# A change to a kernel

A Trainium2 kernel in raw Bass. Each change is traced through the code before it is run; then its result is given, and at the end why.

## The inputs

From the reference program:

~~~python
kernel_name = 'mk_adj_ffn_d2_adj_r2_3c74ca'
~~~

The reference program's inputs, by name, type and shape:

~~~text
x: float32 [128, 64, 128]
adj: int32 [128, 64, 64]
nodemask: float32 [128, 64]
L0_gnn_weight: float32 [3, 128, 128]
L0_gnn_w_ih: float32 [384, 128]
L0_gnn_w_hh: float32 [384, 128]
L0_gnn_b_ih: float32 [384]
L0_gnn_b_hh: float32 [384]
L0_ffn_Wg: float32 [8, 128]
L0_ffn_bg: float32 [8]
L0_ffn_W1: float32 [8, 512, 128]
L0_ffn_b1: float32 [8, 512]
L0_ffn_W2: float32 [8, 128, 512]
L0_ffn_b2: float32 [8, 128]
L1_gnn_W_fwd: float32 [128, 128]
L1_gnn_W_bwd: float32 [128, 128]
L1_gnn_W_loop: float32 [128, 128]
L1_gnn_Wg_fwd: float32 [128, 128]
L1_gnn_Wg_bwd: float32 [128, 128]
L1_gnn_Wg_loop: float32 [128, 128]
L1_gnn_b_fwd: float32 [39, 128]
L1_gnn_b_bwd: float32 [39, 128]
L1_gnn_b_loop: float32 [1, 128]
L1_gnn_bg_fwd: float32 [39, 128]
L1_gnn_bg_bwd: float32 [39, 128]
L1_gnn_bg_loop: float32 [1, 128]
L1_ffn_Wr: float32 [128, 8]
L1_ffn_br: float32 [8]
L1_ffn_ln_g: float32 [8, 128]
L1_ffn_ln_b: float32 [8, 128]
L1_ffn_W1: float32 [8, 128, 512]
L1_ffn_b1: float32 [8, 512]
L1_ffn_W2: float32 [8, 512, 128]
L1_ffn_b2: float32 [8, 128]
~~~

## The kernel

This version passes the check below. Parts that the changes do not touch are left out, as marked.

~~~python
import math
from contextlib import ExitStack
import concourse.bass as bass
from concourse import mybir
F32 = mybir.dt.float32
F16 = mybir.dt.float16
I32 = mybir.dt.int32
ALU = mybir.AluOpType
ACT = mybir.ActivationFunctionType
AX_X = mybir.AxisListType.X
P = 128
NODES = 64
E = 8
HID = 512
CH = HID // P
LAYERS = 3
QUAD = 4
GT = 4
# ... lines 19 to 28 left out
PS = AS * WS
# ... lines 30 to 33 left out
def wait_from(eng, sem, value):
    if not isinstance(value, int) or value > 0:
        eng.wait_ge(sem, value)
# ... lines 37 to 40 left out
def program(nc, ins, out):
    TOK = ins["x"].shape[0] * NODES
    NT = TOK // P
    NG = NT // GT
# ... lines 45 to 51 left out
    with ExitStack() as ctx:
        def sb(name, shape, dt, c=ctx):
            return c.enter_context(nc.sbuf_tensor(name, shape, dt))
# ... lines 55 to 60 left out
        X = sb("X", [P, NT, P], F32)
        ADJ = sb("ADJ", [P, NT, NODES], I32)
        MASK = sb("MASK", [P, NT, P], F16)
# ... lines 64 to 67 left out
        ROWS = ROWS32[:, :, :].bitcast(F16)
        ident = sb("ident", [P, P], F16)
        identf = sb("identf", [P, P], F32)
        before = sb("before", [P, P], F16)
# ... lines 72 to 76 left out
        WHH = sb("WHH", [P, 2, 3 * P], F16)
        WIH = sb("WIH", [P, LAYERS, 2, 3 * P], F16)
# ... lines 79 to 87 left out
        WREL = sb("WREL", [P, 3, 2, 2 * P], F16)
        WGATE = sb("WGATE", [P, 2, 2, E], F16)
        VT = sb("VT", [P, 112], F32)
# ... lines 91 to 93 left out
        S = sb("S", [P, NT, E], F32)
# ... lines 95 to 149 left out
def setup(nc, block, keep, over, ins, k):
    X, ADJ, MASK = k["X"], k["ADJ"], k["MASK"]
    banks, VT, NT, NBLK = k["banks"], k["VT"], k["NT"], k["NBLK"]
    ident, identf = k["ident"], k["identf"]
    with ExitStack() as ctx:
        def sb(name, shape, dt):
            return ctx.enter_context(nc.sbuf_tensor(name, shape, dt))
        def sem(name):
            return keep.enter_context(nc.semaphore(name))
# ... lines 159 to 175 left out
        def _(sp):
# ... lines 177 to 200 left out
            sp.dma_start(X[:, :, :], k["x_v"]).then_inc(x_loaded, 16)
# ... lines 202 to 256 left out
        def _(dve):
# ... lines 258 to 262 left out
            def split(hi, lo, src, scale):
                link(dve.tensor_scalar(hi, src, scale, None, ALU.mult))
                dve.scalar_tensor_tensor(out=lo, in0=src, scalar=scale, in1=hi, op0=ALU.mult, op1=ALU.subtract)
# ... lines 266 to 278 left out
            dve.tensor_scalar(k["gru_b"][:, 3:4], VT[:, k["C_HH"] + 2:k["C_HH"] + 3], PS, None, ALU.mult)
            link(dve.tensor_copy(k["gru_b"][:, 2:3], VT[:, k["C_IH"] + 2:k["C_IH"] + 3]))
            dve.tensor_scalar(k["gru_b"][:, 4:5], k["gru_b"][:, 1:2], -1.0, None, ALU.mult)
            split(k["WGATE"][:, 0, 0, :], k["WGATE"][:, 0, 1, :], VT[:, k["C_WG"]:k["C_WG"] + E], WS)
            split(k["WHH"][:, 0, :], k["WHH"][:, 1, :], flat(ST[:, 3:6, :]), WS)
            for l in range(LAYERS):
                dve.wait_ge(small_ps, 14 + l)
                dve.tensor_copy(prod[:, l, :], banks[l][:, 0:3 * P]).then_inc(small_sb, 1)
            dve.wait_ge(small_sb, 7)
            for l in range(LAYERS):
                split(k["WIH"][:, l, 0, :], k["WIH"][:, l, 1, :], prod[:, l, :], WS)
            for n in range(3):
                dve.wait_ge(small_ps, 17 + n)
                link(dve.tensor_copy(prod[:, 3 + n, P:2 * P], banks[n][:, 0:P]))
                link(dve.tensor_copy(prod[:, 3 + n, 0:P], banks[n][:, P:2 * P]))
                split(k["WREL"][:, n, 0, :], k["WREL"][:, n, 1, :], prod[:, 3 + n, 0:2 * P], WS)
            dve.wait_ge(adj_loaded, 16)
            dve.wait_ge(mask_zero, 1)
            rows = k["revidx"][:, :].rearrange("p (e o) -> p e o", o=1).to_broadcast([P, E, E])
            cols = k["revidx"][:, :].rearrange("p (o e) -> p o e", o=1).to_broadcast([P, E, E])
            dve.tensor_tensor(k["upto"][:, :, :], cols, rows, ALU.is_ge)
            for h in range(2):
                part = slice(h * NODES, (h + 1) * NODES)
                dve.tensor_scalar(MASK[part, :, part], ADJ[part, :, :], 0, None, ALU.not_equal)
def tile_of(buf, t):
    return flat(buf[:, bass.ds(t, 1), :])
def tiles_of(buf, t, n):
    return buf[:, bass.ds(t, n), :]
def passes(pe, out, lhs, rhs, start, stop):
    pe.matmul(out, lhs(0), rhs(0), start=start, stop=False, skip_group_check=True)
    pe.matmul(out, lhs(0), rhs(1), start=False, stop=False, skip_group_check=True)
    return pe.matmul(out, lhs(1), rhs(0), start=False, stop=stop, skip_group_check=True)
def part_norm(dve, k, x_of, st, mv, sems, n, var=None):
    stats_done, aggr_done, var_done = sems[0:3]
    dve.memset(k["hold"][:, :], 0.0)
    for q in range(GT):
        i = dve.bn_stats(st[:, q, :], x_of(q))
    i.then_inc(stats_done, 1)
    dve.wait_ge(stats_done, n)
    dve.memset(k["hold"][:, :], 0.0)
    for q in range(GT):
        i = dve.bn_aggr(mv[:, q, :], st[:, q, :])
    i.then_inc(aggr_done, 1)
    dve.wait_ge(aggr_done, n)
    dve.tensor_scalar(mv[:, :, 1] if var is None else var, mv[:, :, 1], EPS, None, ALU.add).then_inc(var_done, 1)
def root(pool, k, mv, rstd, sems, n, var=None):
    pool.wait_ge(sems[2], n)
    pool.tensor_tensor(rstd[:, :], mv[:, :, 1] if var is None else var, k["mhalf"][:, 0:GT], ALU.pow).then_inc(sems[3], 1)
def finish_norm(dve, x_of, out_of, mv, rstd, sems, n):
    dve.wait_ge(sems[3], n)
    for q in range(GT):
        i = dve.tensor_scalar(out_of(q), x_of(q), mv[:, q, 0:1], rstd[:, q:q + 1], ALU.subtract, ALU.mult)
    i.then_inc(sems[4], 1)
def lo_part(dve, out, src, hi):
    return dve.scalar_tensor_tensor(out=out, in0=src, scalar=AS, in1=hi, op0=ALU.mult, op1=ALU.subtract)
def staggered(eng, n, ring, stages):
    deepest = max(d for d, _ in stages)
    first = -(-(deepest + ring) // ring)
    def step(s, j):
        for d, do in stages:
            if not isinstance(s, int) or 0 <= s - d < n:
                do(s - d, (j - d) % ring)
    for s in range(min(first * ring, n + deepest)):
        step(s, s % ring)
    if first < n // ring:
        with eng.Fori(first, n // ring) as i:
            for j in range(ring):
                step(ring * i + j, j)
    for s in range(max(first, n // ring) * ring, n + deepest):
        step(s, s % ring)
def first_norm(nc, block, keep, over, ins, k):
    X, ROWS, NG, ident, banks = k["X"], k["ROWS"], k["NG"], k["ident"], k["banks"]
    W = (k["W1"], k["W2"])
    PARTS, WIDE = 4, E * HID // 4
    with ExitStack() as ctx:
        def sb(name, shape):
            return [ctx.enter_context(nc.sbuf_tensor(f"n_{name}{p}", shape, F32)) for p in range(2)]
        def sem(name):
            return keep.enter_context(nc.semaphore("n_" + name))
        norm, st, mv, rstd = sb("norm", [P, GT, P]), sb("st", [P, GT, 6]), sb("mv", [P, GT, 2]), sb("rstd", [P, GT])
# ... lines 359 to 364 stand in the diff
        piece = lambda buf, i: buf[:, i % PARTS * WIDE:(i % PARTS + 1) * WIDE]
        @block.sync
        def _(sp):
            sp.dma_start(stage[0][:, :].rearrange("p (n d) -> p n d", d=P),
                         ins["L0_ffn_W1"].rearrange("e (c p) d -> p (e c) d", p=P)).then_inc(loaded[0], 16)
            sp.dma_start(stage[1][:, :].rearrange("p (e h) -> p e h", e=E),
                         ins["L0_ffn_W2"].rearrange("e d h -> d e h")).then_inc(loaded[1], 16)
        @block.vector
        def _(dve):
# ... lines 374 to 381 stand in the diff
                lo_part(dve, rows[:, :, P:2 * P], norm[p][:, :, :], rows[:, :, 0:P]).then_inc(lo, 1)
            def fine(i):
                dve.wait_ge(w_hi, i + 1)
                dve.scalar_tensor_tensor(out=piece(SPL[:, 1, :], i), in0=piece(stage[i // PARTS], i), scalar=WS,
                                         in1=piece(SPL[:, 0, :], i), op0=ALU.mult, op1=ALU.subtract).then_inc(w_lo, 1)
            for s in range(NG + 2):
                if s < NG:
                    stats(s, s % 2)
                if 0 <= s - 2:
                    los(s - 2, s % 2)
                if 0 <= s - 1 < NG:
                    norms(s - 1, (s - 1) % 2)
                if 0 <= s - 6 < 2 * PARTS:
                    fine(s - 6)
# ... lines 396 to 402 stand in the diff
                wait_from(act, w_ps, 2 * (i - PARTS) + 2)
                act.activation(piece(SPL[:, 0, :], i), piece(stage[i // PARTS], i), ACT.Copy, scale=WS).then_inc(w_hi, 1)
            def turned(i):
                for s in range(2):
                    act.wait_ge(w_ps, 2 * i + s + 1)
                    act.activation(piece(W[i // PARTS][:, s, :], i), banks[(2 * i + s) % 8][:, :].bitcast(F16),
                                   ACT.Copy).then_inc(w_sb, 1)
            for g in range(NG):
                his(g, g % 2)
                if 0 <= g - 4 < 2 * PARTS:
                    coarse(g - 4)
                if 0 <= g - 6 < 2 * PARTS:
                    turned(g - 6)
        @block.tensor
        def _(pe):
            for i in range(2 * PARTS):
                for s in range(2):
                    pe.wait_ge((w_hi, w_lo)[s], i + 1)
                    wait_from(pe, w_sb, 2 * i + s - 7)
                    for n in range(8):
                        t = pe.transpose(banks[(2 * i + s) % 8][:, n * 64:(n + 1) * 64].bitcast(F16),
                                         piece(SPL[:, s, :], i)[:, n * P:(n + 1) * P], ident[:, :])
                    t.then_inc(w_ps, 1)
        @block.gpsimd
        def _(pool):
            staggered(pool, NG, 2, [(0, lambda g, p: root(pool, k, mv[p], rstd[p], lns, g + 1))])
class Route:
    def __init__(self, nc, ctx, keep, k, tag, T, room=None):
        def sb(name, shape, dt=F32):
            return ctx.enter_context(nc.sbuf_tensor(tag + "_" + name, shape, dt))
        def sem(name):
            return keep.enter_context(nc.semaphore(tag + "_" + name))
        wide = sb("wide", [P, 6 * T * E]) if room is None else room
        part = lambda a, n: wide[:, a * T * E:(a + n) * T * E]
        pair = lambda a: part(a, 2).rearrange("p (c t e) -> p c t e", c=2, e=E)
        single = lambda a: part(a, 1).rearrange("p (t e) -> p t e", e=E)
        self.tmp, self.hot = pair(0), pair(2)
        self.rest, self.slot = single(4), single(5)
        self.top = [sb(f"top{c}", [P, T]) for c in range(2)]
        self.second, self.gap = sb("second", [P, T]), sb("gap", [P, T])
        self.row = sb("row", [P, 2, T])
        self.both = sb("both", [P, T, E], F16)
        self.chain, self.picked, self.gapped, self.ranked, self.weighed, self.placed = (
            sem(n) for n in ("chain", "picked", "gapped", "ranked", "weighed", "placed"))
        self.links = 0
def tag_of(k, t0, n, word):
    return k["ROWS32"][:, t0:t0 + n, P + word:P + word + 1].bitcast(F32)
def by_tile(a, T):
    return a.rearrange("p (t o) -> p t o", o=1).to_broadcast([P, T, E])
def by_expert(a, T):
    return a.rearrange("p (o e) -> p o e", o=1).to_broadcast([P, T, E])
def linked(dve, R):
    def link(i):
        R.links += 1
        i.then_inc(R.chain, 1)
        dve.wait_ge(R.chain, R.links)
    return link
def first_choice(dve, k, R, t0, T):
    link = linked(dve, R)
    S, revidx = tiles_of(k["S"], t0, T), by_expert(k["revidx"][:, :], T)
    tmp, hot, rest = R.tmp[:, 0, 0:T, :], R.hot[:, 0, 0:T, :], R.rest[:, 0:T, :]
    who = tag_of(k, t0, T, 3)
    link(dve.tensor_reduce(R.top[0][:, 0:T], S, AX_X, ALU.max))
    link(dve.tensor_tensor(tmp, S, by_tile(R.top[0][:, 0:T], T), ALU.is_equal))
    link(dve.tensor_tensor(tmp, tmp, revidx, ALU.mult))
    link(dve.tensor_reduce(who, tmp, AX_X, ALU.max))
    link(dve.tensor_tensor(hot, revidx, who.to_broadcast([P, T, E]), ALU.is_equal))
    link(dve.scalar_tensor_tensor(out=rest, in0=hot, scalar=-BIG, in1=S, op0=ALU.mult, op1=ALU.add))
    link(dve.tensor_reduce(R.top[1][:, 0:T], rest, AX_X, ALU.max))
    dve.tensor_tensor(R.gap[:, 0:T], R.top[0][:, 0:T], R.top[1][:, 0:T], ALU.subtract).then_inc(R.gapped, 1)
def second_choice(dve, k, R, T):
    link = linked(dve, R)
    revidx = by_expert(k["revidx"][:, :], T)
    tmp, hot, rest = R.tmp[:, 1, 0:T, :], R.hot[:, 1, 0:T, :], R.rest[:, 0:T, :]
    link(dve.tensor_tensor(tmp, rest, by_tile(R.top[1][:, 0:T], T), ALU.is_equal))
    link(dve.tensor_tensor(tmp, tmp, revidx, ALU.mult))
    link(dve.tensor_reduce(R.second[:, 0:T], tmp, AX_X, ALU.max))
    link(dve.tensor_tensor(hot, revidx, by_tile(R.second[:, 0:T], T), ALU.is_equal))
    dve.tensor_tensor(R.both[:, 0:T, :], R.hot[:, 0, 0:T, :], hot, ALU.add).then_inc(R.picked, 1)
def weigh(act, k, R, b, t0, T):
    act.wait_ge(R.gapped, b + 1)
    act.activation(k["prob"][:, t0:t0 + T], R.gap[:, 0:T], ACT.Sigmoid, scale=1 / PS)
    act.activation(tag_of(k, t0, T, 1), R.gap[:, 0:T].rearrange("p (t o) -> p t o", o=1), ACT.Sigmoid, scale=-1 / PS)\
# ... lines 486 to 516 left out
        def sb(name, shape):
            return ctx.enter_context(nc.sbuf_tensor(tag + "_" + name, shape, F32))
# ... lines 519 to 608 left out
def gated_graph(nc, block, keep, over, ins, k, sent):
    X, MASK, ROWS, WHH, WIH, ADJ, S = (k[n] for n in ("X", "MASK", "ROWS", "WHH", "WIH", "ADJ", "S"))
# ... lines 611 to 618 left out
    with ExitStack() as ctx:
        def sb(name, shape, dt):
            return ctx.enter_context(nc.sbuf_tensor(name, shape, dt))
        def sem(name):
            return keep.enter_context(nc.semaphore("a_" + name))
# ... lines 624 to 626 left out
        R, Z, Y = ([sb(f"a_{n}{j}", [P, GW], F32) for j in two] for n in ("R", "Z", "Y"))
# ... lines 628 to 630 left out
        norm = [sb(f"a_norm{j}", [P, GT, P], F32) for j in two]
        xT = [sb(f"a_xT{j}", [P, 2, GW], F16) for j in two]
        st, mv = ([sb(f"a_{n}{j}", [P, GT, w], F32) for j in two] for n, w in (("st", 6), ("mv", 2)))
        rstd = [sb(f"a_rstd{j}", [P, GT], F32) for j in two]
# ... lines 635 to 644 left out
        lns = [sem(n) for n in ("stats", "aggr", "var", "rstd", "norm")]
# ... lines 646 to 671 left out
        def _(sp):
# ... lines 673 to 681 left out
            def turn(g):
                sp.wait_ge(s_lo, g + 1)
                wait_from(sp, s_ps, g - 1)
                for q in range(GT):
                    sp.dma_start_transpose(xT[g % 2][:, :, q * P:(q + 1) * P], tile_of(ROWS, GT * g + q)[:, 0:2 * P])\
# ... lines 687 to 703 left out
        def _(pe):
# ... lines 705 to 710 left out
            def aggregate(m, it, l, p):
# ... lines 712 to 714 left out
                for q in range(GT):
                    t = GT * (QUAD * it + p) + q
                    for s in range(2):
                        h = tok[p][:, s, q, :] if l else tile_of(ROWS, t)[:, s * P:(s + 1) * P]
                        i = pe.matmul(AG[:, q * P:(q + 1) * P], h, tile_of(MASK, t),
# ... lines 720 to 729 left out
            def start(g):
                wait_from(pe, begun, g)
                for q in range(GT):
                    for s in range(2):
                        i = pe.matmul(TR[:, q * P:(q + 1) * P], tile_of(ROWS, GT * g + q)[:, s * P:(s + 1) * P],
# ... lines 735 to 746 left out
            def late_turn(p):
# ... lines 748 to 750 left out
                for s in range(2):
                    for q in range(GT):
                        i = pe.transpose(TRh[:, s, q * P:(q + 1) * P],
                                         tile_of(ROWS, GT * g + q)[:, s * P:(s + 1) * P], ident[:, :])
# ... lines 755 to 838 left out
        def _(act):
# ... lines 840 to 851 left out
            def reset(n):
                act.wait_ge(r_ps, n + 1)
                act.activation(R[n % 2][:, :], BR[:, :], ACT.Sigmoid, bias=gru_b[:, 0:1], scale=1 / PS)\
                    .then_inc(r_sb, 1)
            def counter(n):
                act.wait_ge(z_ps, n + 1)
                act.activation(Y[n % 2][:, :], BZ[:, :], ACT.Sigmoid, bias=gru_b[:, 4:5], scale=-1 / PS)\
                    .then_inc(y_sb, 1)
            def update(n):
                act.activation(Z[n % 2][:, :], BZ[:, :], ACT.Sigmoid, bias=gru_b[:, 1:2], scale=1 / PS)\
                    .then_inc(z_sb, 1)
            def new(n):
                act.wait_ge(t2, n + 1)
                act.activation(TT[n % 2][:, :], TT[n % 2][:, :], ACT.Tanh, bias=gru_b[:, 2:3], scale=1 / PS)\
# ... lines 866 to 870 left out
            def his(g):
                act.wait_ge(lns[4], g + 1)
                act.activation(tiles_of(ROWS, GT * g, GT)[:, :, 0:P], norm[g % 2][:, :, :], ACT.Copy, scale=AS)\
# ... lines 874 to 883 left out
            def parts(m):
                for i in pieces_at(m):
# ... lines 886 to 888 left out
                    act.activation(cut[i % 2][:, 0, :], raw[i % 4], ACT.Copy, scale=gain[:, i:i + 1] if i < E else WS)\
# ... lines 890 to 927 left out
        def _(dve):
# ... lines 929 to 931 left out
            def end(g):
                xg = flat(tiles_of(X, GT * g, GT))
# ... lines 934 to 966 left out
            def stats(g):
                dve.wait_ge(x_new, g + 1)
                part_norm(dve, k, lambda q: tile_of(X, GT * g + q), st[g % 2], mv[g % 2], lns, g + 1)
            def norms(g):
                wait_from(dve, s_lo, g - 1)
                finish_norm(dve, lambda q: tile_of(X, GT * g + q), lambda q: norm[g % 2][:, q, :], mv[g % 2],
                            rstd[g % 2], lns, g + 1)
            def los(g):
                dve.wait_ge(s_hi, g + 1)
                rows = tiles_of(ROWS, GT * g, GT)
                lo_part(dve, rows[:, :, P:2 * P], norm[g % 2][:, :, :], rows[:, :, 0:P]).then_inc(s_lo, 1)
# ... lines 978 to 1083 left out
        def _(pool):
            def norm_root(g):
                root(pool, k, mv[g % 2], rstd[g % 2], lns, g + 1)
# ... lines 1087 to 1110 left out
def experts(nc, block, keep, over, k, tag, func, b1_col, b2_col, m, sent, first):
# ... lines 1112 to 1117 left out
    with ExitStack() as ctx:
        def sb(name, shape, dt):
            return ctx.enter_context(nc.sbuf_tensor("e" + tag + name, shape, dt))
        def sem(name):
            return keep.enter_context(nc.semaphore("e" + tag + name))
# ... lines 1123 to 1271 left out
        def _(act):
            def step(b, j, i, v):
                pieces = [(owner_of(act, at), cols) for at, cols in parts(b)]
                wait_from(act, yT_ps, b - RING + 1)
                def hidden(c):
                    act.wait_ge(h_ps, 4 * b + c + 1)
                    wait_from(act, h_lo, 4 * b + c - 3)
                    for e, cols in pieces:
                        t = act.activation(hf[c][:, cols], HB[c][:, cols], func,
                                           bias=VT[:, bass.ds(e * CH + b1_col + c, 1)], scale=1 / PS)
                    t.then_inc(h_f32, 1)
                def hi(c):
                    act.wait_ge(h_f32, 4 * b + c + 1)
                    act.activation(hs[j][:, 0, c, :], hf[c][:, :], ACT.Copy, scale=AS).then_inc(h_hi, 1)
# ... lines 1286 to 1292 left out
        def _(dve):
            def lo(b, j, c):
# ... lines 1295 to 1328 left out
            for c in range(CH):
                lo(0, 0, c)
            late_table(dve, k, B, listed)
            def step(b, j, i, v):
# ... lines 1333 to 1338 left out
                for c in range(CH):
                    if not last(b):
                        lo(b + 1, (j + 1) % RING, c)
# ... lines 1342 to 1350 left out
def mix(dve, k, G, t0, sem_half, sem_full, n):
    xg = flat(tiles_of(k["X"], t0, GT))
# ... lines 1353 to 1369 left out
def relational(nc, block, keep, over, ins, k, sent):
    X, MASK, ADJ, ROWS, WREL, WGATE, S = (k[n] for n in ("X", "MASK", "ADJ", "ROWS", "WREL", "WGATE", "S"))
    ident, banks, NG, NT = k["ident"], k["banks"], k["NG"], k["NT"]
    with ExitStack() as ctx:
        def sb(name, shape, dt):
            return ctx.enter_context(nc.sbuf_tensor("c_" + name, shape, dt))
        def sem(name):
            return keep.enter_context(nc.semaphore("c_" + name))
# ... lines 1378 to 1387 left out
        st, mv = ([[sb(f"{n}{a}{p}", [P, GT, w], F32) for p in two] for a in range(2)] for n, w in (("st", 6), ("mv", 2)))
        var = [sb(f"var{p}", [P, 3 * GT], F32) for p in two]
        rstd = [sb(f"rs{j}", [P, 3 * GT], F32) for j in range(4)]
# ... lines 1391 to 1416 left out
        (rv_set, rows_packed, g_zero, g_clip, g_ps, g_at, g_hg_ps, g_hg, g_bias, g_sum, g_sig, g_val, g_hi, g_ops,
         g_used) = (sem("g_" + n) for n in ("rv", "packed", "zero", "clip", "ps", "at", "hgps", "hg", "bias", "sum",
# ... lines 1419 to 1424 left out
        xs_of = lambda g: (lambda q: tile_of(X, GT * g + q))
# ... lines 1426 to 1433 left out
        def _(pool):
# ... lines 1435 to 1437 left out
            def roots(s):
                lo, hi = 0 if s < NG else GT, 3 * GT if 3 <= s < NG + 3 else GT
# ... lines 1440 to 1443 left out
                if lo < hi:
                    pool.tensor_tensor(rstd[s % 4][:, lo:hi], var[s % 2][:, lo:hi], k["mhalf"][:, lo:hi], ALU.pow)\
# ... lines 1446 to 1475 left out
        def _(pe):
# ... lines 1477 to 1498 left out
            def neighbours(g, p):
                pe.wait_ge(v_lo, g + 1)
                wait_from(pe, rel_sb, g - 1)
                for q in range(GT):
                    for s in range(2):
                        i = pe.matmul(RL[p][:, q * P:(q + 1) * P], tile_of(MASK, GT * g + q), vs[:, s, q, :],
# ... lines 1505 to 1529 left out
            def turn_b(g):
                pe.wait_ge(lo_c, g + 1)
                wait_from(pe, b_sb, g)
                for s in range(2):
                    for q in range(GT):
                        i = pe.transpose(TBh[:, s, q * P:(q + 1) * P],
                                         tile_of(ROWS, GT * g + q)[:, s * P:(s + 1) * P], ident[:, :])
# ... lines 1537 to 1560 left out
        def _(act):
            def relu(g, p):
                act.wait_ge(rel_ps, g + 1)
                wait_from(act, x_rel, g)
                act.activation(flat(rl[:, :, :]), RL[p][:, :], ACT.Relu, scale=1 / WS).then_inc(rel_sb, 1)
            def sig(g, p):
                for v in two:
                    act.wait_ge(v_ps, 2 * g + v + 1)
                    act.activation(sg[p][:, 2 * v:2 * v + 2, :], Vv[v][:, :, 1, :], ACT.Sigmoid, scale=1 / PS)\
                        .then_inc(sg_sb, 1)
            def normed(out, g, scale, shift):
                for q in range(GT):
                    i = act.activation(out[:, q, :], tile_of(X, GT * g + q), ACT.Identity, bias=shift[:, q:q + 1],
                                       scale=scale[:, q:q + 1])
                return i
            def norms_a(g, p):
                act.wait_ge(shifted_a, g + 1)
                normed(norm_a[p], g, rstd[g % 4], shift_a[p]).then_inc(norm_as, 1)
                act.wait_ge(norm_as, g + 1)
                act.activation(flat(tok_a[p][:, 0, :, :]), flat(norm_a[p][:, :, :]), ACT.Copy, scale=AS)\
                    .then_inc(hi_a, 1)
            def norms_c(g, p):
                act.wait_ge(shifted_c, g + 1)
                normed(norm_c, g, rstd[(g + 3) % 4][:, GT:2 * GT], shift_c[p]).then_inc(norm_cs, 1)
                act.wait_ge(norm_cs, g + 1)
                act.activation(tiles_of(ROWS, GT * g, GT)[:, :, 0:P], norm_c[:, :, :], ACT.Copy, scale=AS)\
# ... lines 1587 to 1626 left out
        def _(dve):
            def moments(g, st, mv, stats_done, aggr_done):
# ... lines 1629 to 1634 left out
                for q in range(GT):
                    i = dve.bn_aggr(mv[:, q, :], st[:, q, :])
                i.then_inc(aggr_done, 1)
                dve.wait_ge(aggr_done, g + 1)
            def mixture(g, p):
                dve.wait_ge(gathered[p], 16 * (g - p) + 32)
                mix(dve, k, G[p], GT * g, half, full, g + 1)
                moments(g, st[0][p], mv[0][p], stats_a, aggr_a)
                dve.tensor_scalar(var[p][:, 0:GT], mv[0][p][:, :, 1], EPS, None, ALU.add).then_inc(var_a, 1)
            def shifts_a(g, p):
                dve.wait_ge(rooted, g + 1)
                dve.scalar_tensor_tensor(out=shift_a[p][:, :], in0=mv[0][p][:, :, 0], scalar=-1.0,
                                         in1=rstd[g % 4][:, 0:GT], op0=ALU.mult, op1=ALU.mult).then_inc(shifted_a, 1)
            def shifts_c(g, p):
                once, twice = rstd[(g + 3) % 4][:, 2 * GT:], rstd[(g + 3) % 4][:, GT:2 * GT]
                dve.wait_ge(rooted, g + 4)
                dve.tensor_tensor(back_c[:, :], var[1 - p][:, GT:2 * GT], twice, ALU.mult).then_inc(spread_c, 1)
                dve.scalar_tensor_tensor(out=shift_c[p][:, :], in0=mv[1][p][:, :, 0], scalar=-1.0,
# ... lines 1653 to 1661 left out
            def sums(g, p):
                xg = flat(tiles_of(X, GT * g, GT))
# ... lines 1664 to 1666 left out
                moments(g, st[1][p], mv[1][p], stats_c, aggr_c)
                v = mv[1][p][:, :, 1]
# ... lines 1669 to 1719 left out
            def scores(g):
                dve.wait_ge(score_ps, g + 1)
                sg4 = tiles_of(S, GT * g, GT)
                dve.tensor_tensor(sg4, SC[:, 0:GT * E].rearrange("p (q e) -> p q e", e=E),
                                  rstd[(g + 3) % 4][:, 2 * GT:].rearrange("p (q o) -> p q o", o=1).to_broadcast([P, GT, E]),
# ... lines 1725 to 1764 left out
def combine(nc, k):
    NG, X = k["NG"], k["X"]
    RG = 4
    with ExitStack() as ctx:
        def sem(name):
            return ctx.enter_context(nc.semaphore("d_" + name))
# ... lines 1771 to 1789 left out
        def _(act):
            def group(g):
                act.wait_ge(full, g + 1)
                act.dma_start(k["out_v"][:, bass.ds(GT * g, GT), :], tiles_of(X, GT * g, GT)).then_inc(stored, 16)
# ... lines 1794 to 1814 left out
~~~

## The check

Each version is built for the chip and then run in the instruction-level simulator with its race detector on. The run must end, and the outputs must be finite and agree with the reference within bounds. A version can fail by a data race, a semaphore race, a deadlock, NaN or inf, wrong values, a read of memory that it has not written, or a refusal by the build. The simulator fills memory that was never written with NaN and refuses most reads of bytes that still belong to an earlier tile. The race detector takes semaphore waits and drains, with what follows from them, as order. Queue order serves between TensorE's matmuls and transposes, except in the row-tile case below; on another engine it does not order a compute instruction's write after an earlier compute instruction's read, whatever the distance. It also counts as data races, when nothing orders them, two engines on one PSUM bank and 32-partition quadrant, reads included; two matmuls from different row tiles of one tiling mode into one bank and quadrant; and two Pool instructions in which different Q7 cores both read or both write the same 16 partitions, the cores being counted from each operand's start partition. A wait on an engine's compute instruction covers its earlier compute instructions. Most reads of SBUF or PSUM bytes last written under another tensor's name are refused, padding included.

## Change 1, to the kernel above

~~~diff
--- before.py
+++ after.py
@@ -359,6 +359,8 @@
         stage = sb("stage", [P, E * HID])
         SPL = ctx.enter_context(nc.sbuf_tensor("n_split", [P, 2, E * HID], F16))
         lns = [sem(n) for n in ("stats", "aggr", "var", "rstd", "norm")]
+        shift = sb("shift", [P, GT])
+        shifted, act_norm = sem("shifted"), sem("act_norm")
         hi, lo = sem("hi"), sem("lo")
         loaded = [sem(f"loaded{m}") for m in range(2)]
         w_hi, w_lo, w_ps, w_sb = (sem(n) for n in ("w_hi", "w_lo", "w_ps", "w_sb"))
@@ -374,8 +376,14 @@
             def stats(g, p):
                 part_norm(dve, k, lambda q: tile_of(X, GT * g + q), st[p], mv[p], lns, g + 1)
             def norms(g, p):
+                if p:
+                    dve.wait_ge(lns[3], g + 1)
+                    dve.scalar_tensor_tensor(out=shift[p][:, :], in0=mv[p][:, :, 0], scalar=-1.0, in1=rstd[p][:, :],
+                                             op0=ALU.mult, op1=ALU.mult).then_inc(shifted, 1)
+                    return
                 wait_from(dve, hi, g - 1)
-                finish_norm(dve, lambda q: tile_of(X, GT * g + q), lambda q: norm[p][:, q, :], mv[p], rstd[p], lns, g + 1)
+                finish_norm(dve, lambda q: tile_of(X, GT * g + q), lambda q: norm[p][:, q, :], mv[p], rstd[p], lns,
+                            g + 1)
             def los(g, p):
                 dve.wait_ge(hi, g + 1)
                 rows = tiles_of(ROWS, GT * g, GT)
@@ -396,7 +404,16 @@
         @block.scalar
         def _(act):
             def his(g, p):
-                act.wait_ge(lns[4], g + 1)
+                if p:
+                    act.wait_ge(shifted, g // 2 + 1)
+                    wait_from(act, lo, g - 1)
+                    for q in range(GT):
+                        i = act.activation(norm[p][:, q, :], tile_of(X, GT * g + q), ACT.Identity,
+                                           bias=shift[p][:, q:q + 1], scale=rstd[p][:, q:q + 1])
+                    i.then_inc(act_norm, 1)
+                    act.wait_ge(act_norm, g // 2 + 1)
+                else:
+                    act.wait_ge(lns[4], g // 2 + 1)
                 act.activation(tiles_of(ROWS, GT * g, GT)[:, :, 0:P], norm[p][:, :, :], ACT.Copy, scale=AS).then_inc(hi, 1)
             def coarse(i):
                 act.wait_ge(loaded[i // PARTS], 16)
~~~

### Trace

**1. Hunks.**
- Hunk 1 adds `shift = sb("shift", [P, GT])`, two fp32 buffers of 16 bytes per partition, and the semaphores `shifted` and `act_norm`.
- Hunk 2 changes `norms(g, p)`. For odd g the vector queue now waits on `lns[3]`, computes `shift[p]` from `mv[p]` and `rstd[p]`, increments `shifted` and returns. Even g keeps `finish_norm`, only rewrapped.
- Hunk 3 changes `his(g, p)`. For odd g the scalar queue waits on `shifted` and `lo`, writes `norm[p]` with four Identity activations that read `X`, `shift[p]` and `rstd[p]`, increments and waits `act_norm`, then does the old Copy. For even g the wait becomes `lns[4] >= g // 2 + 1`.

**2. Space and legality.** Growth is 32 bytes per partition, so no sum is needed. The new vector instruction takes `mv[p][:, :, 0]` of [P, 4] with stride 2, `rstd[p]` of [P, 4] and output [P, 4]. All are fp32 in SBUF and start at partition 0. The activations take [P, 1] bias and scale pointers, which the Trainium skill's ScalarE page allows. `ACT.Identity` with such pointers is also used in `normed`. Nothing here is refused.

**3. Counts on `lns[4]`.** `finish_norm` increments `sems[4]` once per call, and now runs only for g = 0, 2, 4, ... After g = 0 the value is 1, after g = 2 it is 2, after g = 12 it is 7. `his` waits for 0//2+1 = 1, 2//2+1 = 2, 12//2+1 = 7. The counts match and no other increment can meet them.

**4. Counts on `shifted` and `act_norm`.** For g = 1, 3, 5 the vector queue brings `shifted` to 1, 2, 3, and `his` waits for 1, 2, 3. `act_norm` rises once per odd g by the last of four activations, and its wait asks for the same 1, 2, 3. That wait covers the earlier activations on the engine, so the Copy reading all of `norm[1]` is ordered.

**5. Can the queues lock?** The vector loop at s runs `stats(s)`, `los(s - 2)`, `norms(s - 1)`, then `fine(s - 6)`.
- s = 0: stats(0).
- s = 1: stats(1), norms(0), giving `lns[4]` = 1. The scalar queue runs his(0), giving `hi` = 1.
- s = 2: stats(2), los(0) after `hi >= 1`, norms(1) after `lns[3] >= 2`, giving `shifted` = 1. his(1) has no `lo` wait, since g - 1 = 0, and gives `hi` = 2.
- s = 3: stats(3), los(1) after `hi >= 2`, norms(2) after `hi >= 1`.
- s = 4: los(2), norms(3). his(3) needs `lo >= 2`, met by los(1) at s = 3.

In a middle trip, his(7) needs `lo >= 6`, met by los(5) at s = 7, before norms(7) at s = 8. At the end, los(NG - 1) runs at s = NG + 1 and waits `hi >= NG`, after norms(NG - 1) at s = NG. No cycle appears.

**6. Is `norm[1]` overwritten too early?** his(3) writes it. Its last readers are the Copy in his(1) and los(1). `wait_from(act, lo, g - 1)` is `lo >= 2`, which covers los(1), and los(1) itself waited `hi >= 2`, which covers his(1)'s Copy. The new writer is ordered after both. The new readers are ordered too: los(3) waits `hi >= 4`, incremented by the Copy that follows the `act_norm` wait. The even buffer keeps `wait_from(dve, hi, g - 1)`.

**7. Is `shift[1]` overwritten while his(g - 2) reads it?** The norms(3) write comes at s = 4, after los(2), which waits `hi >= 3`. That covers his(1), the last reader. In general los(g - 1) waits `hi >= g`, so this closes.

**8. Is `mv[1]` safe?** norms(1) reads it; stats(3) writes it with `bn_aggr` after `dve.wait_ge(stats_done, n)`. That wait is on a later vector instruction and covers the earlier read. Its values for norms(1) are ordered by the `lns[1]` wait in stats(1).

**9. Is `rstd[1]` safe with its new reader?** Writer: the Pool's `root(g)`, after `pool.wait_ge(sems[2], n)`, with n = g + 1 and no other printed wait; `staggered` calls only `root`. Before the change only the vector engine's `finish_norm` read it, and `var_done` of stats(g + 2), a later vector instruction, covered that read. Now his(g) on the scalar engine reads `scale=rstd[p][:, q:q + 1]`.

Take g = 1. The write of `rstd[1]` that follows is root(3), which waits `lns[2] >= 4`. That increment is the last instruction of stats(3), at the head of s = 3. What the vector queue has waited for by then:
- at s = 2, los(0) waited `hi >= 1`, which covers his(0) only;
- norms(1) waited `lns[3] >= 2`, then issued the shift;
- stats(3) waits only its own `lns[0]` and `lns[1]`.

los(1), which waits `hi >= 2` and would cover his(1), comes after stats(3) in the same trip. his(1) becomes ready at `shifted >= 1`; its four activations and root(3) both lie beyond norms(1) with no edge from one to the other.

**10. Can another chain supply the edge?** For a middle case, g = 7: root(9) waits `lns[2] >= 10` from stats(9) at s = 9. The vector queue has then passed los(6), waiting `hi >= 7`, and at s = 8 fine(2), waiting `w_hi >= 3`. coarse(2) is issued by the scalar loop at g = 6, after his(6) and before his(7). Neither covers his(7). `act_norm` is waited only by the scalar queue, and `w_ps` and `w_sb` are not waited by the Pool. No edge exists.

**11. Do the trips exist?** `coarse(g - 4)` must reach i = 7 and `turned(g - 6)` must reach i = 7 for the weights to be finished, so g reaches 13 and NG is at least 14. root(3) exists, and so do the later pairs. The final pair of odd groups has no following root in this phase.

**12. Other accesses.** The scalar engine's read of `rstd[1]` after root(1) is ordered through `lns[3]` and `shifted`. `X` is read only, after stats that `shifted` follows. The affine `x * rstd - mean * rstd` equals the old norm up to fp32 rounding, so values would be near the reference.

**13. Weighing.** Counts, `norm`, `shift`, `mv` and progress all close. One access stays open: root(g + 2) on the Pool writes `rstd[1]` while his(g) on the scalar engine may still read it as a scale, for g = 1 first and then every odd g up to NG - 3. A detector that goes by waits would report it whatever the timing. The forecast is a data race in SBUF.

Verdict before the run: it fails with a data race (chance of passing: 4 in 100).

### Result

The version failed with a data race.

~~~text
RaceCondition: Single-core race (core 0)
WRITE(n_rstd1) without proper synchronization with prior op READ(n_rstd1) which is Activation instruction #3, but this WRITE is only synchronized with Activation instructions through #2.
Prior Instruction I-593 : ACT Activation wait:S[n_shifted]>=1 out=[dt.float32@n_norm1_set:[[512, 128], [1, 128]]] in=[dt.float32@X_set+512:[[8192, 128], [1, 128]], dt.float32@n_shift1_set:[[4, 128], [1, 1]], dt.float32@n_rstd1_set:[[4, 128], [1, 1]], 0] func=ActivationFunctionType.Identity 
Current Instruction I-895 :  PL TensorTensor wait:S[n_var]>=R[Pool_tmp_892] out=[dt.float32@n_rstd1_set:[[4, 128], [1, 4]]] in=[dt.float32@n_mv1_set+1:[[8, 128], [2, 4]], dt.float32@mhalf_set:[[12, 128], [1, 4]]] op=AluOpType.pow  update:S[n_rstd]++1
~~~

## Trying a fix

Step 9 of the trace found it. I-593 is the q = 0 Identity activation of his(1), Activation instruction #3, reading n_rstd1; I-895 is a later odd root on the Pool, whose n_var wait reaches Activation instructions only through #2. The Pool needs his(g - 2) finished before root(g).

~~~diff
--- before.py
+++ after.py
@@ -443,5 +443,8 @@
         @block.gpsimd
         def _(pool):
-            staggered(pool, NG, 2, [(0, lambda g, p: root(pool, k, mv[p], rstd[p], lns, g + 1))])
+            def norm_root(g, p):
+                wait_from(pool, hi, g - 1)
+                root(pool, k, mv[p], rstd[p], lns, g + 1)
+            staggered(pool, NG, 2, [(0, norm_root)])
 class Route:
     def __init__(self, nc, ctx, keep, k, tag, T, room=None):
~~~

The Copy of his(g - 2) brings hi to g - 1, and it follows that trip's Identity reads, so root(g) is ordered after them. No cycle arises: los(g - 2) already waits for hi >= g - 1 at s = g, one trip before norms(g) needs root(g). The next increment of hi follows that los wait, so the count stays ordered. The remaining risk is a fault elsewhere that this race hid. Chance of passing: 91 in 100.

The patched version passed the check.

The pass confirms that waiting for `hi` at g - 1 before `root` closes the race; the patched version was not run on a chip. The patch cures the fault and keeps the change, but adds more order than needed. Even groups, whose `rstd[0]` only `finish_norm` reads, wait too, and odd groups also wait for the Copy. That gives up the overlap of `root(g)` with the Copy of `his(g - 2)`. No other printed line needs mending.

## Why change 1 failed

A new write of a buffer must be ordered after every engine's last read of it. Before the change only `finish_norm` read `rstd`, on the vector engine, so the later `var_done` increment covered the read; `root` kept that wait when the normalising reads of odd groups moved to ACT.

A chip is exposed too. The Trainium skill's architecture page calls unsynchronised access to the same memory a real hazard. An early root would scale group 1 with group 3's values.

The trace in hindsight. The forecast of a data race was right. Step 9 decided it, and step 10 showed the same gap for g = 7.

Step 11 is false in "The final pair of odd groups has no following root in this phase". Only the last odd group lacks one; `root(g + 2)` exists for every earlier odd g, as step 13's "up to NG - 3" has it for even NG.

The pass of the patched version agrees with steps 5 to 8, which found no other fault in progress, `norm`, `shift` or `mv`.

To carry over. When a read of a reused buffer moves to another engine, find the next writer of that buffer and follow its wait back: an increment from the old reader's engine no longer covers the read unless that engine has first waited, directly or through another engine, on the new reader.
